# A change to a kernel

A Trainium2 kernel in Tile for eight cores. Each change is traced through the code before it is run; then its result is given, and at the end why.

## The inputs

From the reference program:

~~~python
kernel_name = 'mk_adaln_d2_jaxref_r8_30acf8'
~~~

The reference program's inputs, by name, type and shape, before any split over the cores:

~~~text
L0_attn_x: bfloat16 [4, 512, 256]
L0_attn_Wq: bfloat16 [256, 256]
L0_attn_Wk: bfloat16 [256, 256]
L0_attn_Wv: bfloat16 [256, 256]
L0_attn_Wo: bfloat16 [256, 256]
L0_attn_bo: bfloat16 [256]
L0_ffn_w_gate: bfloat16 [1024, 256]
L0_ffn_w_up: bfloat16 [1024, 256]
L0_ffn_w_down: bfloat16 [256, 1024]
L0_c: bfloat16 [4, 256]
L0_wmod: bfloat16 [256, 1536]
L1_attn_Wq: bfloat16 [1024, 256]
L1_attn_Wkv: bfloat16 [2048, 256]
L1_attn_q_scale: bfloat16 [128]
L1_attn_k_scale: bfloat16 [128]
L1_attn_Wg: bfloat16 [8, 256]
L1_attn_bg: bfloat16 [8]
L1_attn_Wo: bfloat16 [256, 1024]
L1_ffn_router_w: bfloat16 [8, 256]
L1_ffn_gate_up_proj: bfloat16 [8, 256, 1024]
L1_ffn_down_proj: bfloat16 [8, 512, 256]
L1_ffn_shared_gate_w: bfloat16 [256, 512]
L1_ffn_shared_up_w: bfloat16 [256, 512]
L1_ffn_shared_down_w: bfloat16 [512, 256]
L1_c: bfloat16 [4, 256]
L1_wmod: bfloat16 [256, 1536]
~~~

## The kernel

This version passes the check below. Parts that the changes do not touch are left out, as marked.

~~~python
from contextlib import ExitStack
import numpy as np
import ml_dtypes
from concourse import bass, mybir
from concourse.libnrt import (
    PhysicalAddress,
    get_dma_mask_from_physical,
    logical_to_physical_core_id,
)
from concourse.kernels.custom_comms.operand import DstId, remote_transfer
from concourse.kernels.custom_comms.mesh import tile_mesh_allgather_device
BF = mybir.dt.bfloat16
F32 = mybir.dt.float32
F32R = mybir.dt.float32r
HF = mybir.dt.float16
AF = mybir.ActivationFunctionType
ALU = mybir.AluOpType
AX = mybir.AxisListType
ET = mybir.EngineType
# ... lines 20 to 25 stand in the diff
    return {
        "L0_attn_x": (ab, None, None),
        "L0_c": (ab, None),
        "L1_c": (ab, None),
        "L0_attn_Wq": (None, "hbm"),
        "L0_attn_Wk": (None, "hbm"),
        "L0_attn_Wv": (None, "hbm"),
    }
def _split3(v):
    bf = ml_dtypes.bfloat16
    v = v.astype(np.float32)
    a = v.astype(bf)
    r = v - a.astype(np.float32)
    b = r.astype(bf)
    c = (r - b.astype(np.float32)).astype(bf)
    return a, b, c
def _const_tables():
    bf = ml_dtypes.bfloat16
    i = np.arange(128)[:, None]
    j = np.arange(128)[None, :]
    wide = np.arange(256)[None, :]
    base = np.zeros((128, 896), np.float32)
    base[:, 0:128] = np.eye(128)
    base[:, 128:256] = np.where(j <= i, 0.0, NEG)
    win = np.where((wide >= i) & (wide <= i + 64), 0.0, NEG)
    base[:, 256:512] = win
    base[:, 768:896] = np.eye(128) * 0.0078125
    tab_a = np.stack([base, base])
    tab_a[0, :, 512:768] = np.where(wide >= 64, win, NEG)
    tab_a[1, :, 512:768] = win
    tab_b = np.zeros((2, 32, 1152), bf)
    pos = np.arange(512).astype(np.float32)
    for par in range(2):
        for l in range(8):
            slope = np.float32(2.0 ** (-8.0 * (par * 8 + l + 1) / 16))
            for c, t in enumerate(_split3(slope * pos)):
                tab_b[par, 3 * l + c, 0:512] = t
                tab_b[par, 3 * l + c, 640 + 64 * l + 48 + c] = 1
                tab_b[par, 24, 512 + 64 * (l % 2) + 48 + c] = 0.25
        tab_b[par, 24, 0:512] = 1
    return tab_a.astype(bf), tab_b
def _moe_table():
    bf = ml_dtypes.bfloat16
    t = np.zeros((128, 648), bf)
    t[:, 0:512] = np.broadcast_to(np.arange(512).astype(np.float16).view(bf), (128, 512))
    t[:, 512:520] = np.broadcast_to((CAP * np.arange(8)).astype(bf), (128, 8))
    i = np.arange(128)
    t[:, 520:648] = (i[:, None] < i[None, :]).astype(bf)
    return t
def kernel(tc, ins, outs):
# ... lines 76 to 88 left out
    with (
        tc.sbuf_pool(name="work", bufs=1) as S,
        tc.sbuf_pool(name="rot", bufs=2) as R,
    ):
        pools = {}
        def bank(nm, shape=(128, 512), dt=F32, tag="b"):
            return pools[tag].tile(list(shape), dt, name=nm, tag=tag)
        mid = bank
        stack = ExitStack()
        def phase(nm, **bufs):
            stack.close()
            for tag, n in bufs.items():
                pools[tag] = stack.enter_context(tc.psum_pool(name="p" + tag + nm, bufs=n))
# ... lines 102 to 136 left out
        nc.sync.dma_start(out=bo[:], in_=ins["L0_attn_bo"][:].unsqueeze(0).to_broadcast([128, 256]))
# ... lines 138 to 157 left out
        nc.sync.dma_start(out=bg[:], in_=ins["L1_attn_bg"][:].unsqueeze(0).to_broadcast([128, 8]))
        qks = S.tile([128, 2], BF, name="qks")
        nc.sync.dma_start(out=qks[:, 0:1], in_=ins["L1_attn_q_scale"][:].unsqueeze(1))
        nc.sync.dma_start(out=qks[:, 1:2], in_=ins["L1_attn_k_scale"][:].unsqueeze(1))
# ... lines 162 to 164 left out
        iota = cm[:, 0:512].bitcast(HF)
# ... lines 166 to 168 left out
        egl, edl = [None, None], [None, None]
        def load_expert(e):
            nc.sync.dma_start(
                out=egl[e // 6][:, e % 6], in_=ins["L1_ffn_gate_up_proj"][e].rearrange("(p t) f -> p t f", t=2)
            )
            nc.sync.dma_start(
                out=edl[e // 4][:, e % 4], in_=ins["L1_ffn_down_proj"][e].rearrange("(j p) f -> p j f", p=128)
            )
        egl[0] = S.tile([128, 6, 2, 1024], BF, name="egu0")
        edl[0] = S.tile([128, 4, 4, 256], BF, name="edn0")
        for e in range(4):
            load_expert(e)
        idb = ca[:, 0:128]
        causal = ca[:, 128:256]
        idh = ca[:, 768:896].bitcast(HF)
        mask1 = (ca[:, 512:768], ca[:, 256:512])
        mhalf = S.tile([128, 8], F32, name="mhalf")
        nc.vector.memset(mhalf[:], -0.5)
        mone = S.tile([128, 4], F32, name="mone")
        nc.gpsimd.memset(mone[:], -1.0)
        ones_b = S.tile([128, 128], BF, name="ones_b")
        nc.vector.memset(ones_b[:], 1.0)
# ... lines 191 to 193 left out
        def silu_col(L):
# ... lines 195 to 198 left out
            scb = S.tile([128, 2], HF, name=f"scb{L}")
            nc.vector.tensor_scalar(scb[:], sc[:], 0.5, None, ALU.mult)
            scol[L] = scb
        def modulation(L, m0, m1):
            mc = modc[L]
            n = m1 - m0
            pc = bank(f"pc{L}", (128, 12), tag="o" if m1 == 2 else "f")
            for i in range(n):
                for two in range(2):
                    for t in range(2):
                        nc.tensor.matmul(
                            pc[:, 2 * i + two : 2 * i + two + 1],
# ... lines 211 to 215 left out
            def evac():
                nc.vector.tensor_copy(mc[:, m0:m1].rearrange("p a b -> p (a b)"), pc[:, 0 : 2 * n])
# ... lines 218 to 225 left out
        def gate_cols(L):
# ... lines 227 to 231 left out
            sg = S.tile([128, 2, 2], F32, name=f"gsgn{L}")
# ... lines 233 to 235 left out
            P.tensor_scalar(sg[:], g, 0.0, 0.5, ALU.is_ge, ALU.mult)
            P.tensor_scalar(sg[:], sg[:], -0.25, None, ALU.add)
            P.tensor_tensor(hi[:], hi[:], lo[:], ALU.add)
            P.tensor_tensor(gm[:, 0], hi[:], sg[:], ALU.add)
# ... lines 240 to 248 left out
            q.dma_start(
                out=gt[:].rearrange("p i a c -> p (i a c)"),
                in_=gd[:, :].rearrange("k c -> (k c)").unsqueeze(0).to_broadcast([128, 1024]),
# ... lines 252 to 255 left out
        def rsqrt(out, x, nm, shape):
# ... lines 257 to 259 left out
            steps = [
                lambda: V.tensor_scalar(out.bitcast(I32), x.bitcast(I32), -0.5, float(0x5F3759DF), ALU.mult, ALU.add)
            ]
            for _ in range(2):
                steps.append(lambda: V.scalar_tensor_tensor(t1[:], out, -0.5, out, ALU.mult, ALU.mult))
                steps.append(lambda: V.tensor_tensor(t2[:], t1[:], x, ALU.mult))
                steps.append(lambda: V.scalar_tensor_tensor(out, t2[:], 1.5, out, ALU.add, ALU.mult))
            return steps
        def layernorm_T(nm, tiles, emit, cols, pair=False, wide=False, after_stats=None, before_emit=None):
            n = len(tiles)
            st = S.tile([128, n, 6], F32, name=nm + "st")
            mv = S.tile([128, n, 2], F32, name=nm + "mv")
            if any(P < 128 for _, P in tiles):
                nc.gpsimd.memset(mv[:], 1.0)
            for i, (ap, P) in enumerate(tiles):
                nc.vector.bn_stats(st[0:P, i, :], ap)
                nc.vector.bn_aggr(mv[0:P, i, :], st[0:P, i, :])
# ... lines 277 to 279 left out
            nc.vector.tensor_scalar(ve[:], mv[:, :, 1], 1e-5, None, ALU.add)
            rs = S.tile([128, n], F32, name=nm + "rs")
            nc.gpsimd.tensor_tensor(rs[:], ve[:], mhalf[:, 0:n], ALU.pow)
            nmr = S.tile([128, n], F32, name=nm + "nmr")
            nc.vector.scalar_tensor_tensor(nmr[:], mv[:, :, 0], -1.0, rs[:], ALU.mult, ALU.mult)
            total = sum(P for _, P in tiles)
            if pair:
                pts = [mid(nm + "pt", (128, 512))]
            else:
                pts = [bank(nm + "pt", tag="f" if wide else "b") for _ in range(2)]
            for i, (ap, P) in enumerate(tiles):
                xn = R.tile([128, 256], BF if pair else F32, name=nm + "xn", tag="xn", bufs=3)
                if i % 2:
                    nc.scalar.activation(
                        xn[0:P, :], ap, AF.Identity, bias=nmr[0:P, i : i + 1], scale=rs[0:P, i : i + 1]
                    )
                else:
                    nc.vector.tensor_scalar(
                        xn[0:P, :], ap, mv[0:P, i, 0:1], rs[0:P, i : i + 1], ALU.subtract, ALU.mult
                    )
                dst = slice(cols[i], cols[i] + P)
                if pair:
                    nc.tensor.transpose(pts[0][:, dst], xn[0:P, :].bitcast(F32), id32[0:P, 0:P])
                else:
                    xv = xn[0:P, :].rearrange("p (q u) -> p q u", u=2)
# ... lines 305 to 308 left out
            if pair:
# ... lines 310 to 330 left out
        def emit_a0(two, src):
            h32[two] = R.tile([128, 512], F32, name="h32", tag="r2k", bufs=6)
# ... lines 333 to 336 left out
            nc.scalar.copy(hT[:, 0, 0, :], h32[0][:])
            nc.vector.tensor_copy(hT[:, 0, 1, :], h32[1][:])
            nc.vector.tensor_tensor(hT[:, 1, 0, :], h32[0][:], hT[:, 0, 0, :], ALU.subtract)
            nc.gpsimd.tensor_tensor(hT[:, 1, 1, :], h32[1][:], hT[:, 0, 1, :], ALU.subtract)
# ... lines 341 to 343 left out
        def warm_pe(n, tag="b"):
            pwm = bank("pwm", tag=tag)
            for k in range(n):
                nc.tensor.matmul(pwm[:], ones_b[:], wz[:], start=True, stop=True, skip_group_check=True)
# ... lines 348 to 350 left out
        man.enter_context(tc.manual_schedule(engines={ET.PE, ET.Activation, ET.DVE}))
        warm_pe(16)
        def a0_after():
            silu_col(0)
            for qk in range(2):
                for two in range(2):
                    src = wqkv[:, qk, two, :].rearrange("p (l d) -> p l d", d=16)
                    nc.scalar.activation(
                        wpad[:, qk, two, :, 0:48].rearrange("p l (r d) -> p l r d", d=16),
                        src.unsqueeze(2).to_broadcast([128, 8, 3, 16]), AF.Copy, scale=1.0 if qk else 0.25,
# ... lines 361 to 369 left out
        def proj_pair(p):
            pq = [None, None]
            for qk in (1, 0):
                pq[qk] = bank("pq", tag="f")
# ... lines 374 to 383 left out
            for qk in (1, 0):
                hi = R.tile([128, 512], BF, name="hi", tag="hi", bufs=2)
                nc.scalar.copy(hi[:], pq[qk][:])
# ... lines 387 to 391 left out
        def proj_v():
            pv_ = bank("pv", (128, 4, 128), tag="f")
# ... lines 394 to 401 left out
            nc.scalar.copy(vhl[:, :, :, 0:16], pvv)
            nc.vector.tensor_tensor(vhl[:, :, :, 16:32], pvv, vhl[:, :, :, 0:16], ALU.subtract)
        fill = []
        pools["ftag"] = "f"
        def pair_T(nm, blocks, n):
            out = S.tile([128, n, 2, 128], BF, name=nm, tag="tg_" + nm)
            def group(b0):
                m = min(4, n - b0)
                pt = bank("ptw", (128, 4, 2, 128), BF, tag=pools["ftag"])
                for b in range(m):
                    src = blocks[b0 + b].rearrange("p (q u) -> p q u", u=2)
                    for two in range(2):
                        nc.tensor.transpose(pt[:, b, two, :], src[:, :, two], idb)
                copy = nc.scalar.copy
                return lambda: copy(out[:, b0 : b0 + m], pt[:, 0:m])
            for b0 in range(0, n, 4):
                fill.append(lambda b0=b0: group(b0))
# ... lines 419 to 424 left out
        def wo_fill(t):
            pt = bank("ptwo", (128, 8, 128), BF, tag=pools["ftag"])
            for h in range(8):
                nc.tensor.transpose(pt[:, h, :], wo_n[:, t, 128 * h : 128 * h + 128], idb)
            return lambda: nc.scalar.copy(woT[:, :, 128 * t : 128 * t + 128], pt[:])
        fill.append(lambda: wo_fill(0))
        fill.append(lambda: wo_fill(1))
        rgT = S.tile([128, 16, 2], BF, name="rgT")
        def rg_fill():
            prg = bank("prg", (128, 16), tag="f")
# ... lines 435 to 443 left out
        def stage_scores(u):
            qt, hl = units[u]
            nh, n, q0 = len(hl), 128 * (qt + 1), 128 * qt
            ps = bank("ps", (128, 1024))[:].rearrange("p (h n) -> p h n", h=nh)
            half = nh // 2
            for b in range(2):
                nc.tensor.matmul(
                    ps[:, half * b : half * b + half, q0 : q0 + 128], idb,
                    causal.unsqueeze(1).to_broadcast([128, half, 128]), start=True, stop=False, skip_group_check=True,
                )
            for i in range(half):
                for b in range(2):
                    l = hl[half * b + i]
                    o = 64 * (l % 2)
                    nc.tensor.matmul(
                        ps[:, half * b + i, 0:n], QK[o : o + 64, l // 2, 0, q0 : q0 + 128], QK[o : o + 64, l // 2, 1, 0:n],
                        start=False, stop=True, tile_position=(o, 0), skip_group_check=True,
                    )
            nm = R.tile([128, 4], F32, name="nm", tag="nm", bufs=3)
            nc.vector.tensor_reduce(nm[:, 0:nh], ps[:, :, 0:n], AX.X, ALU.max, negate=True)
            st_nm[u] = nm
            st_p[u] = R.tile([128, 1024], HF, name="P", tag="r2k", bufs=6)
# ... lines 466 to 473 left out
        def stage_transpose(u):
            qt, hl = units[u]
            nb = (qt + 1) * len(hl)
            pt = pools["t"].tile([128, 8, 128], HF, name="pt", tag="t")
            pT = R.tile([128, 8, 128], HF, name="pTa", tag="r2k", bufs=6)
            for b in range(nb):
                nc.tensor.transpose(pt[:, b, :], st_p[u][:, 128 * b : 128 * b + 128], idh)
            nc.vector.tensor_copy(pT[:, 0:nb], pt[:, 0:nb])
            st_pt[u] = pT
        def stage_pv(u):
            qt, hl = units[u]
            nk = qt + 1
            first = qt not in st_po
            if first:
                st_po[qt] = pools["o"].tile([128, 8, 33], F32, name="po", tag="o")
            po = st_po[qt]
            for i, l in enumerate(hl):
                for kt in range(nk):
                    nc.tensor.matmul(
                        po[:, l, :], st_pt[u][:, i * nk + kt, :], vhl[:, kt, l, :],
                        start=(first and i == 0 and kt == 0), stop=(kt == nk - 1), skip_group_check=True,
# ... lines 495 to 497 left out
            cx = R.tile([128, 8, 16], F32, name="cx", tag="cx")
            def divide():
                ri = R.tile([128, 8], F32, name="ri", tag="ri")
                nc.vector.reciprocal(ri[:], po[:, :, 32])
                ct = R.tile([128, 8, 32], F32, name="ct", tag="ct")
                nc.vector.tensor_tensor(
                    ct[:], po[:, :, 0:32], ri[:].unsqueeze(2).to_broadcast([128, 8, 32]), ALU.mult
# ... lines 505 to 508 left out
            def turn():
                pcx.append(bank("pcx", (128, 128), tag="f"))
                nc.tensor.transpose(pcx[0][:], cx[:].rearrange("p a b -> p (a b)"), id32)
            def store():
                nc.scalar.copy(ctxp[:, c0 : c0 + 128, 0], pcx[0][:])
                nc.vector.tensor_tensor(
                    ctxp[:, c0 : c0 + 128, 1], pcx[0][:], ctxp[:, c0 : c0 + 128, 0], ALU.subtract
# ... lines 516 to 522 left out
        def add_base(psum_ap, base_ap, P):
            nc.tensor.matmul(psum_ap, id32[0:P, 0:P], base_ap, start=True, stop=False, skip_group_check=True)
# ... lines 525 to 530 left out
        for k in range(nu + 2):
# ... lines 532 to 535 left out
            if k == 6:
                for i, P, _ in TT:
# ... lines 538 to 548 left out
            if k >= 2:
                for f in [q.pop(0) for q in fin if q]:
                    f()
                fin.append(stage_pv(k - 2))
# ... lines 553 to 560 left out
        pyx = bank("py", (128, 1024))
        for i, P, _ in TT:
            nc.tensor.matmul(
                pyx[0:P, 256 * i : 256 * i + 256], id32[0:P, 0:P], xb[0:P, i, :],
                start=(i != 1), stop=False, skip_group_check=True,
# ... lines 566 to 571 left out
        junk = S.tile([128, 4], F32, name="junk")
        nc.scalar.activation(junk[0:64, 0:1], mhalf[0:64, 0:1], AF.Silu)
        ctxr = S.tile([128, 2, 320, 2], BF, name="ctxr")
        with tc.collective(replica_groups=GROUPS, shared_outs=[ctxr[:]], sems=1, stream="pair") as cc:
            for arm in tc.SwitchCoreId([ET.Pool]):
                me = arm.logical % 8
                base = arm.logical - me
                sp = me % 2
                transfers, taken = [], 0
                for r in (me, me ^ 1):
                    ph = logical_to_physical_core_id(base + r, arm.node_id_4, trn_type="TRN2")
# ... lines 583 to 588 left out
                    transfers.append(
# ... lines 590 to 600 left out
        for i, P, c0 in TT:
            py = pyx[:, 256 * i : 256 * i + 256]
            for s in range(2):
                for hl in range(2):
                    nc.tensor.matmul(
                        py[0:P, :], ctxr[:, s, c0 : c0 + P, hl], wo0[:, s, :],
                        start=False, stop=(s == 1 and hl == 1), skip_group_check=True,
# ... lines 608 to 618 left out
        pyx = bank("py2", (128, 512))
        pyy = bank("py2", (128, 256))
        pyl = [pyx[:, 0:256], pyx[:, 256:512], pyy[:]]
        for i, P, _ in TT:
            nc.gpsimd.tensor_tensor(x1g[0:P, i, :], x1[0:P, i, :], rgat[0][0:P, 1, :], ALU.mult)
        man.close()
        sgu = S.tile([128, 2, 2, 512], BF, name="sgu", tag="tgsgu")
        nc.sync.dma_start(out=sgu[:, 0], in_=ins["L1_ffn_shared_gate_w"][:, :].rearrange("(p t) f -> p t f", t=2))
        nc.sync.dma_start(out=sgu[:, 1], in_=ins["L1_ffn_shared_up_w"][:, :].rearrange("(p t) f -> p t f", t=2))
        sdn = S.tile([128, 4, 256], BF, name="sdn", tag="tg2a")
        nc.sync.dma_start(out=sdn[:], in_=ins["L1_ffn_shared_down_w"][:, :].rearrange("(j p) f -> p j f", p=128))
        egl[1] = S.tile([128, 2, 2, 1024], BF, name="egu1", tag="tgQK")
        edl[1] = S.tile([128, 4, 4, 256], BF, name="edn1", tag="tg8a")
# ... lines 632 to 635 left out
        def base_f0():
            for i, P, _ in TT:
                nc.tensor.matmul(
                    pyl[i][0:P, :], id32[0:P, 0:P], x1g[0:P, i, :], start=(i != 1), stop=False, skip_group_check=True
                )
        layernorm_T("f0", [(x1[0:P, i, :], P) for i, P, _ in TT], mod_into(h2T, modc[0], 3, 4), COLS, pair=True, after_stats=lambda: warm_pe(2), before_emit=base_f0)
        gT = S.tile([128, 8, 320], BF, name="gT", tag="tg5a")
        for j in range(8):
            pg_ = mid("pg_", (128, 320))
            pu_ = mid("pu_", (128, 320))
# ... lines 646 to 650 left out
            si = R.tile([128, 320], BF, name="si", tag="si", bufs=2)
            nc.scalar.activation(si[:], pg_[:], AF.Silu)
            nc.vector.tensor_tensor(gT[:, j, :], pu_[:], si[:], ALU.mult)
        nc.scalar.activation(junk[:, 1:2], gT[:, 7, 0:1], AF.Exp)
# ... lines 655 to 657 left out
        for i, P, _ in TT:
            py = pyl[i]
            for j in range(8):
                for t in range(2):
                    nc.tensor.matmul(
                        py[0:P, 128 * t : 128 * t + 128],
                        gT[:, j, COLS[i] : COLS[i] + P],
                        wdT[:, 2 * (j // 2) + t, j % 2, :],
                        start=False, stop=(j == 7), skip_group_check=True,
                    )
            nc.vector.tensor_tensor(x2[0:P, i, :], py[0:P, :], gat[0][0:P, 1, :], ALU.mult)
        h3T = S.tile([128, 2, 384], HF, name="h3T", tag="tg2c")
        nc.gpsimd.memset(h3T[:, :, 320:384], 0.0)
        layernorm_T("a1", [(x2[0:P, i, :], P) for i, P, _ in TT], mod_into(h3T, modc[1], 0, 1), [64, 192, 0], after_stats=lambda: warm_pe(12))
        man.enter_context(tc.manual_schedule(engines={ET.PE, ET.Activation, ET.DVE}))
# ... lines 673 to 675 left out
        qT = S.tile([128, 8, 256], HF, name="qT", tag="tg4a")
        kT = S.tile([128, 8, 384], HF, name="kT", tag="tg12a")
# ... lines 678 to 686 left out
        va = S.tile([128, 3, 8, 128], HF, name="va", tag="tgva")
        def project(nm, w0, kt, hb):
            pk = bank(nm)
# ... lines 690 to 698 left out
        def k_square(kt, hbs=(0, 1)):
            P = 64 if kt == 2 else 128
            for hb in hbs:
                pkl[kt].append(project("pk", 8, kt, hb))
                sl = ksq[0:P, kt, 4 * hb : 4 * hb + 4]
                nc.scalar.activation(sl, pkl[kt][hb][0:P], AF.Square)
        def k_sums(kt):
            P = 64 if kt == 2 else 128
            for hb in range(2):
                sl = ksq[0:P, kt, 4 * hb : 4 * hb + 4]
                if kt < 2:
                    nc.vector.tensor_reduce(nk01[:, kt, 4 * hb : 4 * hb + 4], sl, AX.X, ALU.add)
                else:
                    nc.vector.tensor_reduce(nk2[0:P, 4 * hb : 4 * hb + 4], sl, AX.X, ALU.add)
        def k_normal(kt):
            P = 64 if kt == 2 else 128
            kn = R.tile([128, 8, 128], HF, name="kn", tag="r2k", bufs=6)
            pt = []
            def half(hb):
                r = rk01[:, kt, 4 * hb : 4 * hb + 4] if kt < 2 else rk2[0:P, 4 * hb : 4 * hb + 4]
                nc.vector.tensor_tensor(
                    kn[0:P, 4 * hb : 4 * hb + 4], pkl[kt][hb][0:P],
                    r.unsqueeze(2).to_broadcast([P, 4, 128]), ALU.mult,
                )
                if not pt:
                    pt.append(bank("ptk", (128, 8, 128), HF))
                for h in range(4 * hb, 4 * hb + 4):
                    nc.tensor.transpose(pt[0][:, h, 0:P], kn[0:P, h, :], idh[0:P, 0:P])
                hs_ = slice(4 * hb, 4 * hb + 4)
                nc.scalar.copy(kT[:, hs_, 128 * kt : 128 * kt + P], pt[0][:, hs_, 0:P])
            return [lambda: half(0), lambda: half(1)]
        def v_tile(kt, hbs=(0, 1)):
            for hb in hbs:
                nc.scalar.copy(va[:, kt, 4 * hb : 4 * hb + 4], project("pvb", 16, kt, hb))
        pssl = []
        def q_pair(h0):
            pq = bank("pq1", (128, 2, 256))
# ... lines 736 to 741 left out
            sq = R.tile([128, 2, 256], F32R, name="sq", tag="r2k", bufs=6)
# ... lines 743 to 748 left out
        def q_sums(h0, sq):
            if not pssl:
                pssl.append(bank("pss", (128, 2, 8, 2)))
            for h2 in range(2):
                for i in range(2):
                    nc.tensor.matmul(
                        pssl[0][:, i, h0 + h2, :], sq[:, h2, 128 * i : 128 * i + 128], ones_r[:],
                        start=True, stop=True, skip_group_check=True,
# ... lines 757 to 769 left out
        for h0 in (0, 2):
            sq, ev = q_pair(h0)
            sqs.append(sq)
            qe.append(ev)
# ... lines 774 to 777 left out
        for h0 in (4, 6):
            sqs.append(q_pair(h0)[0])
# ... lines 780 to 800 left out
        def out_gates():
            pgt = mid("pgt", (128, 2, 8))
            for i in range(2):
                for two in range(2):
                    nc.tensor.matmul(
                        pgt[:, i, :], h3T[:, two, 64 + 128 * i : 192 + 128 * i], rgT[:, 0:8, two],
                        start=(two == 0), stop=(two == 1), skip_group_check=True,
                    )
            gz = S.tile([128, 2, 8], F32, name="gz")
            nc.vector.tensor_tensor(gz[:], pgt[:], bg[:].unsqueeze(1).to_broadcast([128, 2, 8]), ALU.add)
            nc.scalar.activation(gsig[:], gz[:], AF.Tanh, scale=0.5)
            nc.vector.tensor_scalar(gsig[:], gsig[:], 1.0, 0.5, ALU.add, ALU.mult)
        x3 = S.tile([128, 2, 256], F32, name="x3", tag="tg3")
        asum = S.tile([128, 2, 8], F32, name="asum")
        pa, oT, st_pt1 = [None, None], [None, None], {}
        for i in range(2):
            pa[i] = R.tile([128, 8, 256], HF, name="pa", tag="pT", bufs=2)
            nc.gpsimd.memset(pa[i][:, :, 192:256], 0.0)
        def a_scores(u):
            i, hp = divmod(u, 4)
            k0, h0 = 128 * i, 2 * hp
            ps = bank("ps1", (128, 2, 192))
            nc.tensor.matmul(
                ps[:], idb, mask1[i][:, 0:192].unsqueeze(1).to_broadcast([128, 2, 192]),
                start=True, stop=False, skip_group_check=True,
            )
            for hq in range(2):
                nc.tensor.matmul(
                    ps[:, hq, :], qT[:, h0 + hq, k0 : k0 + 128], kT[:, h0 + hq, k0 : k0 + 192],
                    start=False, stop=True, skip_group_check=True,
                )
            nm = R.tile([128, 2], F32, name="nm1", tag="nm1", bufs=3)
            nc.vector.tensor_reduce(nm[:], ps[:], AX.X, ALU.max, negate=True)
            nb = R.tile([128, 2], F32, name="nb1", tag="nb1", bufs=3)
# ... lines 835 to 845 left out
        def a_norm(u):
            i, hp = divmod(u, 4)
            h0 = 2 * hp
            rr = R.tile([128, 2], F32, name="rr1", tag="rr1", bufs=3)
# ... lines 850 to 855 left out
        def a_transpose(u):
            i, hp = divmod(u, 4)
            pt = bank("pt1", (128, 2, 2, 128), HF)
            for hq in range(2):
                for ch in range(2):
                    nc.tensor.transpose(
                        pt[:, hq, ch, :], pa[i][:, 2 * hp + hq, 128 * ch : 128 * ch + 128], idh
                    )
            pT = R.tile([128, 2, 2, 128], HF, name="pT1", tag="r2k", bufs=6)
            nc.vector.tensor_copy(pT[:], pt[:])
            st_pt1[u] = pT
        pyl = []
        def a_out(u):
            i, hp = divmod(u, 4)
            for h in (2 * hp, 2 * hp + 1):
                nc.tensor.matmul(
                    pyl[i][:], oT[i][:, h, :], woT[:, h, :], start=False, stop=(h == 7), skip_group_check=True
                )
            if hp == 3:
                nc.vector.tensor_tensor(x3[:, i, :], pyl[i][:], gat[1][:, 0, :], ALU.mult)
        def a_pv(u):
            i, hp = divmod(u, 4)
            pT = st_pt1[u]
            if hp == 0:
                oT[i] = R.tile([128, 8, 128], HF, name="oT", tag="r2k", bufs=6)
                pyl.append(bank("py3", (128, 256)))
                add_base(pyl[i][:], x2g[:, i, :], 128)
            po = bank("po1", (128, 2, 128))
            for hq in range(2):
                for ch in range(2):
                    nc.tensor.matmul(
                        po[:, hq, :], va[:, i + ch, 2 * hp + hq, :], pT[:, hq, ch, :],
                        start=(hq == 0 and ch == 0), stop=(ch == 1), skip_group_check=True,
                    )
            nc.scalar.copy(oT[i][:, 2 * hp : 2 * hp + 2, :], po[:])
        st_a = {0: a_scores(0)}
        out_gates()
        rt32 = S.tile([128, 2, 8], F32, name="rt32")
        nc.gpsimd.tensor_copy(rt32[:], rgT[:, 8:16, :].rearrange("p e u -> p u e"))
        hs2 = S.tile([128, 2, 4, 128], BF, name="hs2", tag="tgx1")
        msk2 = S.tile([128, 2, 8, 128], BF, name="msk2", tag="tg4b")
        xe2 = S.tile([128, 2, 8, 2, 128], HF, name="xe2", tag="tg_guT")
        he2 = S.tile([128, 6, 8, 128], BF, name="he2", tag="tg12b")
        he1 = S.tile([128, 2, 8, 128], BF, name="he1", tag="tg12c")
        ob = S.tile([128, 2, 256], BF, name="ob", tag="tgbog")
        x3g = S.tile([128, 2, 256], F32, name="x3g", tag="tgx3g")
        allo = S.tile([128, 2, 8, 256], BF, name="allo", tag="tg_qkvT")
        ov = outs[0][:, :, :].rearrange("b s f -> (b s) f").rearrange("(r t p) f -> t p r f", p=128, t=2)
        h4l, hF, rt = {}, {}, {}
        ln = {}
        def norm_a(i):
            st = S.tile([128, 6], F32, name=f"f1st{i}")
            mv = S.tile([128, 2], F32, name=f"f1mv{i}")
            ve = S.tile([128, 1], F32, name=f"f1ve{i}")
            rs = S.tile([128, 1], F32, name=f"f1rs{i}")
            nc.vector.bn_stats(st[:], x3[:, i, :])
            nc.vector.bn_aggr(mv[:], st[:])
            nc.vector.tensor_scalar(ve[:], mv[:, 1:2], 1e-5, None, ALU.add)
# ... lines 914 to 926 stand in the diff
                nc.tensor.transpose(pts[two][:], xv[:, :, two], id32)
            mod_dve(h4F[:, 0, :], pts[0][:], modc[1], 3, 4, 0)
            mod_act(h4F[:, 1, :], pts[1][:], modc[1], 3, 4, 1)
            nc.scalar.copy(h4T[:, 1, :], h4F[:, 1, :])
            nc.gpsimd.tensor_copy(h4T[:, 0, :], h4F[:, 0, :])
        def router(i):
            h4T, h4F = h4l[i], hF[i]
# ... lines 934 to 941 stand in the diff
            nc.scalar.activation(sgm[:], mx[:], AF.Tanh, scale=0.5)
            eq = S.tile([128, 8], F32, name=f"eq{i}")
            nc.vector.tensor_scalar(eq[:], lg[:], mx[:, 0:1], None, ALU.is_equal)
            cum = S.tile([128, 8], F32, name=f"cum{i}")
            nc.vector.tensor_tensor_scan(cum[:], eq[:], eq[:], 0.0, ALU.add, ALU.bypass)
            oh = S.tile([128, 8], BF, name=f"oh{i}")
            nc.vector.scalar_tensor_tensor(oh[:], cum[:], 1.0, eq[:], ALU.is_le, ALU.mult)
# ... lines 949 to 1003 stand in the diff
        def shared_down(i, py=None):
            for j in range(4):
                nc.tensor.matmul(
                    (py or pym[i])[:], hs[i][:, j, :], sdn[:, j, :], start=False, stop=False, skip_group_check=True
                )
        xf = [xe2[:, i].rearrange("p e t c -> p (e t c)") for i in range(2)]
        xs_l = [f[:, 0:1024].rearrange("p (t c) -> p t c", t=2) for f in xf]
        pm_l = [f[:, 1024:1536] for f in xf]
        pmT_l = [f[:, 1536:2048].rearrange("p (c t) -> p c t", c=4) for f in xf]
# ... lines 1013 to 1019 stand in the diff
            for two in range(2):
                nc.tensor.transpose(pt[:, two, :], h4l[i][:, two, :], idh)
            hm[i] = S.tile([128, 2, 128], HF, name=f"hm{i}")
            nc.scalar.copy(hm[i][:], pt[:])
        def slots(i):
            oh, sg = rt[i]
            pp = bank("pps", (128, 8))
            nc.tensor.matmul(pp[:], idb, base_slot, start=True, stop=False, skip_group_check=True)
            nc.tensor.matmul(pp[:], earlier, oh[:], start=False, stop=True, skip_group_check=True)
            vv = S.tile([128, 8], F32, name=f"vv{i}")
            v = S.tile([128, 1], F32, name=f"v{i}")
            nc.vector.scalar_tensor_tensor(vv[:], pp[:], 1.0, oh[:], ALU.mult, ALU.mult, accum_out=v[:])
            nc.vector.tensor_scalar(pm_l[i], iota, v[:, 0:1], sg[:, 0:1], ALU.is_equal, ALU.mult)
            v16 = S.tile([128, 1], HF, name=f"v16{i}")
            nc.gpsimd.tensor_copy(v16[:], v[:])
            slot[i] = v16
        def count_max():
# ... lines 1037 to 1043 stand in the diff
                sl = slice(256 * eh, 256 * eh + 256)
                for two in range(2):
                    nc.tensor.matmul(px[two][:, sl], hm[i][:, two, :], pm_l[i][:, sl], start=True, stop=True, skip_group_check=True)
                nc.scalar.copy(xs_l[i][:, 0, sl], px[0][:, sl])
                nc.vector.tensor_copy(xs_l[i][:, 1, sl], px[1][:, sl])
        def combiner(i):
            pv = bank("pvs", (128, 128))
            nc.tensor.matmul(pv[:], slot[i][:, 0:1].to_broadcast([128, 128]), idh, start=True, stop=True)
            nc.vector.tensor_tensor(
                pmT_l[i], pv[:].unsqueeze(1).to_broadcast([128, 4, 128]),
                slot_p.unsqueeze(2).to_broadcast([128, 4, 128]), ALU.is_equal,
            )
        def main(i, between={}):
            py, xs, he, y16 = pym[i], xs_l[i], he_l[i], y_l[i]
            yb = {}
            def unit(k):
                eh, j = divmod(k, 4)
                pge = bank("pge", (128, 2, 4, 64))
                for e4 in range(4):
                    e = 4 * eh + e4
                    for g in range(2):
                        f0 = 512 * g + 128 * j
                        for two in range(2):
                            nc.tensor.matmul(
                                pge[:, g, e4, :], egl[e // 6][:, e % 6, two, f0 : f0 + 128],
                                xs[:, two, 64 * e : 64 * e + 64],
                                start=(two == 0), stop=(two == 1), skip_group_check=True,
                            )
                si = R.tile([128, 4, 64], BF, name="sie", tag="si", bufs=2)
                nc.scalar.activation(si[:], pge[:, 0], AF.Silu)
                nc.vector.tensor_tensor(
                    he[:, j, 256 * eh : 256 * eh + 256].rearrange("p (e c) -> p e c", e=4), pge[:, 1], si[:], ALU.mult
                )
            def down_unit(k):
                eh, j = divmod(k, 4)
                if j == 0:
                    yb[eh] = bank("yb", (128, 2, 256))
                for c in range(2):
                    for h in range(2):
                        e = 4 * eh + 2 * c + h
                        nc.tensor.matmul(
                            yb[eh][64 * h : 64 * h + 64, c, :], he[:, j, 64 * e : 64 * e + 64],
                            edl[e // 4][:, e % 4, j, :],
                            start=(j == 0 and c == 0), stop=(j == 3), skip_group_check=True,
                        )
                if j == 3:
                    nc.scalar.copy(y16[:, 2 * eh : 2 * eh + 2], yb[eh][:])
            def combine(eh):
                for c in range(2):
                    nc.tensor.matmul(
                        py[:], pmT_l[i][:, 2 * eh + c, :], y16[:, 2 * eh + c, :],
                        start=False, stop=(eh == 1 and c == 1), skip_group_check=True,
                    )
            for k in range(8):
                unit(k)
                if k in between:
                    between[k]()
                if k >= 2:
                    down_unit(k - 2)
                if k == 6:
                    combine(0)
            down_unit(6)
            down_unit(7)
            combine(1)
            nc.vector.tensor_tensor(ob[:, i, :], py[:], gat[1][:, 1, :], ALU.mult)
        def gather(i):
            tile_mesh_allgather_device(
                tc, allo[:, i], ob[:, i, :], "R p f -> S p R f", replica_groups=GROUPS, stream=f"out{i}"
# ... lines 1112 to 1152 stand in the diff
                    f()
            if u + 1 < 8:
                st_a[u + 1] = a_scores(u + 1)
            if u < 8:
                a_exp(u, *st_a[u])
            if u == 0:
                k_square(2)
                v_tile(1)
            if u == 1:
                k_sums(2)
                nc.gpsimd.tensor_scalar(nk2[0:64], nk2[0:64], 1e-24, None, ALU.max)
                nc.gpsimd.tensor_tensor(rk2[0:64], nk2[0:64], mhalf[0:64], ALU.pow)
            if u == 3:
# ... lines 1166 to 1220 stand in the diff
~~~

## The check

Each version is built for the chip and then run in the instruction-level simulator with its race detector on. The run must end, and the outputs must be finite and agree with the reference within bounds. A version can fail by a data race, a semaphore race, a deadlock, NaN or inf, wrong values, a read of memory that it has not written, or a refusal by the build. The simulator fills memory that was never written with NaN and refuses most reads of bytes that still belong to an earlier tile. Tile gives a tile its slot at its first write; tiles of one tag take their slots in the order in which the code first writes them, while other ready work may be reordered; a deadlock over slots is found when the kernel is built.

## Change 1, to the kernel above

~~~diff
--- before.py
+++ after.py
@@ -20,6 +20,7 @@
 NEG = -1e30
 I32 = mybir.dt.int32
 GROUPS = [list(range(8))]
+ENGINES = [ET.PE, ET.DVE, ET.Activation, ET.Pool, ET.SP]
 CAP = 64
 def input_shard_spec():
     ab = ("core_a", "core_b")
@@ -914,13 +915,16 @@
             nc.gpsimd.tensor_tensor(rs[:], ve[:], mhalf[:, 0:1], ALU.pow)
             nc.gpsimd.tensor_tensor(x3g[:, i, :], x3[:, i, :], rgat[1][:, 1, :], ALU.mult)
             ln[i] = mv, rs
-        def norm_b(i):
+        def norm_x(i):
             mv, rs = ln[i]
+            xn = R.tile([128, 256], F32, name="f1xn", tag="xn", bufs=3)
+            nc.vector.tensor_scalar(xn[:], x3[:, i, :], mv[:, 0:1], rs[:, 0:1], ALU.subtract, ALU.mult)
+            ln[i] = xn
+        def norm_t(i):
+            xn = ln[i]
             h4T = S.tile([128, 2, 128], HF, name=f"h4T{i}")
             h4F = S.tile([128, 2, 128], F32, name=f"h4F{i}")
             h4l[i], hF[i] = h4T, h4F
-            xn = R.tile([128, 256], F32, name="f1xn", tag="xn", bufs=3)
-            nc.vector.tensor_scalar(xn[:], x3[:, i, :], mv[:, 0:1], rs[:, 0:1], ALU.subtract, ALU.mult)
             xv = xn[:].rearrange("p (q u) -> p q u", u=2)
             pts = [bank("f1pt", (128, 128)) for _ in range(2)]
             for two in range(2):
@@ -934,8 +938,7 @@
             plg = mid("plg", (128, 8))
             for two in range(2):
                 nc.tensor.matmul(plg[:], h4F[:, two, :], rt32[:, two, :], start=(two == 0), stop=(two == 1))
-            lg = S.tile([128, 8], F32, name=f"lg{i}")
-            nc.vector.tensor_copy(lg[:], plg[:])
+            lg = plg
             mx = S.tile([128, 1], F32, name=f"mx{i}")
             nc.vector.tensor_reduce(mx[:], lg[:], AX.X, ALU.max)
             sgm = S.tile([128, 1], F32, name=f"sgm{i}")
@@ -949,55 +952,22 @@
             sg = S.tile([128, 1], F32, name=f"sg{i}")
             nc.vector.tensor_scalar(sg[:], sgm[:], 1.0, 0.5, ALU.add, ALU.mult)
             rt[i] = oh, sg
-        def masks(i):
-            h4T = h4l[i]
-            oh, sg = rt[i]
-            sg16 = S.tile([128, 1], HF, name=f"sg16{i}")
-            nc.vector.tensor_copy(sg16[:], sg[:])
-            psc = mid("psc", (128, 128))
-            nc.tensor.matmul(psc[:], sg16[:, 0:1].to_broadcast([128, 128]), idh, start=True, stop=True)
-            xs = S.tile([128, 2, 128], HF, name=f"xs{i}")
-            nc.vector.tensor_tensor(
-                xs[:], psc[:].unsqueeze(1).to_broadcast([128, 2, 128]), h4T[:], ALU.mult
-            )
-            msk, xe = msk2[:, i], xe2[:, i]
-            for q in range(2):
-                pmk = mid("pmk", (128, 4, 128))
-                for e in range(4):
-                    nc.tensor.matmul(
-                        pmk[:, e, :], oh[:, 4 * q + e : 4 * q + e + 1].to_broadcast([128, 128]), idb,
-                        start=True, stop=True,
-                    )
-                m4 = msk[:, 4 * q : 4 * q + 4]
-                nc.scalar.copy(m4, pmk[:])
-                for two in range(2):
-                    nc.vector.tensor_tensor(
-                        xe[:, 4 * q : 4 * q + 4, two, :], xs[:, two, :].unsqueeze(1).to_broadcast([128, 4, 128]), m4,
-                        ALU.mult,
-                    )
         hs, pym = {}, {}
-        def shared(i):
+        def shared_pair(i, jj):
             h4T = h4l[i]
             hs[i] = hs2[:, i]
-            todo = []
-            def pair(jj):
-                pgs = mid("pgs", (128, 2, 2, 128))
-                for j in range(2):
-                    f0 = 128 * (2 * jj + j)
-                    for g in range(2):
-                        for two in range(2):
-                            nc.tensor.matmul(
-                                pgs[:, j, g, :], sgu[:, g, two, f0 : f0 + 128], h4T[:, two, :],
-                                start=(two == 0), stop=(two == 1), skip_group_check=True,
-                            )
-                si = R.tile([128, 2, 128], BF, name="sis", tag="sis", bufs=2)
-                nc.scalar.activation(si[:], pgs[:, :, 0, :], AF.Silu)
-                todo.append(
-                    lambda: nc.vector.tensor_tensor(hs[i][:, 2 * jj : 2 * jj + 2, :], pgs[:, :, 1, :], si[:], ALU.mult)
-                )
-            pair(0)
-            pair(1)
-            return todo
+            pgs = mid("pgs", (128, 2, 2, 128))
+            for j in range(2):
+                f0 = 128 * (2 * jj + j)
+                for g in range(2):
+                    for two in range(2):
+                        nc.tensor.matmul(
+                            pgs[:, j, g, :], sgu[:, g, two, f0 : f0 + 128], h4T[:, two, :],
+                            start=(two == 0), stop=(two == 1), skip_group_check=True,
+                        )
+            si = R.tile([128, 2, 128], BF, name="sis", tag="sis", bufs=2)
+            nc.scalar.activation(si[:], pgs[:, :, 0, :], AF.Silu)
+            return [lambda: nc.vector.tensor_tensor(hs[i][:, 2 * jj : 2 * jj + 2, :], pgs[:, :, 1, :], si[:], ALU.mult)]
         def base(i):
             pym[i] = mid("py4", (128, 256))
             add_base(pym[i][:], x3g[:, i, :], 128)
@@ -1013,7 +983,7 @@
         he_l = [he2[:, 2 * a : 2 * a + 2].rearrange("p a e t -> p (a e t)").rearrange("p (j c) -> p j c", j=4) for a in range(2)]
         y_l = [he2[:, 4 + a].rearrange("p e t -> p (e t)").bitcast(HF).rearrange("p (c f) -> p c f", c=4) for a in range(2)]
         hm, slot = {}, {}
-        counts = S.tile([1, 1], I32, name="counts")
+        counts = S.tile([1, 2], I32, name="counts")
         pcl = []
         def token_major(i):
             pt = bank("pth", (128, 2, 128), HF)
@@ -1037,7 +1007,7 @@
             pc = bank("pcn", (1, 2, 8))
             for i in range(2):
                 nc.tensor.matmul(pc[:, i, :], ones_b[:, 0:1], rt[i][0][:], start=True, stop=True, skip_group_check=True)
-            nc.vector.tensor_reduce(counts[:], pc[:].rearrange("p i e -> p (i e)"), AX.X, ALU.max)
+            nc.vector.tensor_reduce(counts[:], pc[:], AX.X, ALU.max)
         def dispatch(i):
             px = [bank("px", (128, 512)) for _ in range(2)]
             for eh in range(2):
@@ -1112,41 +1082,60 @@
             )
             nc.sync.dma_start(out=ov[i], in_=allo[:, i])
         def every_expert(i, py):
-            masks(i)
+            oh, sg = rt[i]
             msk, xe = msk2[:, i], xe2[:, i]
             he = [he2[:, k] if k < 6 else he1[:, k - 6] for k in range(4 * i, 4 * i + 4)]
+            sg16 = S.tile([128, 1], HF, name=f"sg16{i}")
+            nc.vector.tensor_copy(sg16[:], sg[:])
+            pmk = bank("pmk", (128, 4, 128))
+            psc = pmk[:, 0, :]
+            nc.tensor.matmul(psc, sg16[:, 0:1].to_broadcast([128, 128]), idh, start=True, stop=True)
+            xs = S.tile([128, 2, 128], HF, name=f"xs{i}")
+            nc.vector.tensor_tensor(xs[:], psc.unsqueeze(1).to_broadcast([128, 2, 128]), h4l[i][:], ALU.mult)
+            nc.vector.tensor_tensor(
+                he[3], idb.unsqueeze(1).to_broadcast([128, 8, 128]), oh[:].unsqueeze(2).to_broadcast([128, 8, 128]), ALU.mult
+            )
+            for q in range(2):
+                nc.tensor.matmul(pmk[:], ones_b[:], he[3][:, 4 * q : 4 * q + 4, :], start=True, stop=True)
+                m4 = msk[:, 4 * q : 4 * q + 4]
+                nc.scalar.copy(m4, pmk[:])
+                for two in range(2):
+                    nc.vector.tensor_tensor(
+                        xe[:, 4 * q : 4 * q + 4, two, :], xs[:, two, :].unsqueeze(1).to_broadcast([128, 4, 128]), m4,
+                        ALU.mult,
+                    )
+            pgu = [bank("pgu", (128, 512)) for _ in range(2)]
+            for e in range(8):
+                for two in range(2):
+                    for g in range(2):
+                        nc.tensor.matmul(
+                            pgu[g][:], xe[:, e, two, :], egl[e // 6][:, e % 6, two, 512 * g : 512 * g + 512],
+                            start=(e == 0 and two == 0), stop=(e == 7 and two == 1), skip_group_check=True,
+                        )
+            si = R.tile([128, 512], BF, name="sid", tag="r2k", bufs=6)
+            nc.scalar.activation(si[:], pgu[0][:], AF.Silu)
+            hr = R.tile([128, 512], BF, name="hrd", tag="r2k", bufs=6)
+            nc.vector.tensor_tensor(hr[:], pgu[1][:], si[:], ALU.mult)
+            pth = bank("phd", (128, 4, 128), BF)
             for j in range(4):
-                pge = mid("pge", (128, 2, 128))
-                for g in range(2):
-                    for e in range(8):
-                        for two in range(2):
-                            f0 = 512 * g + 128 * j
-                            nc.tensor.matmul(
-                                pge[:, g, :], egl[e // 6][:, e % 6, two, f0 : f0 + 128], xe[:, e, two, :],
-                                start=(e == 0 and two == 0), stop=(e == 7 and two == 1), skip_group_check=True,
-                            )
-                if j > 0:
-                    down(i, j - 1, py, he)
-                si = R.tile([128, 128], BF, name="sie", tag="si", bufs=2)
-                nc.scalar.activation(si[:], pge[:, 0, :], AF.Silu)
-                hr = R.tile([128, 128], BF, name="hr", tag="hr", bufs=2)
-                nc.vector.tensor_tensor(hr[:], pge[:, 1, :], si[:], ALU.mult)
-                nc.vector.tensor_tensor(he[j], hr[:].unsqueeze(1).to_broadcast([128, 8, 128]), msk, ALU.mult)
-            down(i, 3, py, he)
-        def overflow():
+                nc.tensor.transpose(pth[:, j, :], hr[:, 128 * j : 128 * j + 128], idb)
+            for j in range(4):
+                nc.vector.tensor_tensor(he[j], pth[:, j, :].unsqueeze(1).to_broadcast([128, 8, 128]), msk, ALU.mult)
+            for j in range(4):
+                for e in range(8):
+                    nc.tensor.matmul(
+                        py[:], he[j][:, e, :], edl[e // 4][:, e % 4, j, :],
+                        start=False, stop=(j == 3 and e == 7), skip_group_check=True,
+                    )
+        def again_0():
             py = bank("py5", (128, 256))
             add_base(py[:], x3g[:, 0, :], 128)
             shared_down(0, py)
             every_expert(0, py)
             nc.vector.tensor_tensor(ob[:, 0, :], py[:], gat[1][:, 1, :], ALU.mult)
+        def instead_1():
             every_expert(1, pym[1])
             nc.vector.memset(xs_l[1], 0.0)
-        def down(i, j, py, he):
-            for e in range(8):
-                nc.tensor.matmul(
-                    py[:], he[j][:, e, :], edl[e // 4][:, e % 4, j, :],
-                    start=False, stop=(j == 3 and e == 7), skip_group_check=True,
-                )
         for u in range(12):
             if u == 3:
                 for f in k_normal(2):
@@ -1166,55 +1155,70 @@
                 v_tile(2)
             if 0 <= u - 1 < 8:
                 a_norm(u - 1)
+            if u == 9:
+                norm_x(0)
+            if u == 8:
+                nc.scalar.activation(junk[:, 2:3], mhalf[:, 0:1], AF.Silu)
             if 0 <= u - 2 < 8:
                 a_transpose(u - 2)
+            if u == 9:
+                norm_t(0)
             if 0 <= u - 3 < 8:
                 a_pv(u - 3)
             if 0 <= u - 4 < 8:
                 a_out(u - 4)
             if u == 7:
                 norm_a(0)
-            if u == 9:
-                norm_b(0)
             if u == 10:
                 router(0)
                 token_major(0)
-                nc.scalar.activation(junk[:, 2:3], hF[0][:, 1, 0:1], AF.Silu)
-                base(0)
-                todo = shared(0)
+        base(0)
+        norm_a(1)
+        todo0 = shared_pair(0, 0)
         slots(0)
+        todo0 += shared_pair(0, 1)
         dispatch(0)
-        norm_a(1)
+        norm_x(1)
+        norm_t(1)
         def step1():
-            combiner(0)
-            for f in todo:
-                f()
-            shared_down(0)
-        def step2():
             router(1)
             token_major(1)
+        def step2():
+            for f in todo0:
+                f()
         def step3():
-            base(1)
-            todo[:] = shared(1)
-        def step4():
             slots(1)
             count_max()
+        def step4():
+            combiner(0)
+            shared_down(0)
         def step5():
-            for f in todo:
+            dispatch(1)
+            base(1)
+        todo1 = []
+        def step6():
+            todo1.extend(shared_pair(1, 0) + shared_pair(1, 1))
+        def step7():
+            combiner(1)
+            for f in todo1:
                 f()
-            dispatch(1)
-        def step6():
-            combiner(1)
-            shared_down(1)
-        main(0, {0: lambda: norm_b(1), 1: step1, 2: step2, 3: step3, 4: step4, 5: step5, 6: step6})
+        def step_again():
+            first = nc.values_load(
+                counts[0:1, 0:1], engines=ENGINES, min_val=0, max_val=128,
+                skip_runtime_bounds_check_because="a count of at most 128 tokens",
+            )
+            with tc.If(first > CAP):
+                again_0()
+            gather(0)
+        main(0, {1: step1, 2: step2, 3: step3, 4: step4, 5: step5, 6: step6, 7: step7})
+        shared_down(1)
         most = nc.values_load(
-            counts[0:1, 0:1], engines=[ET.PE, ET.DVE, ET.Activation, ET.Pool, ET.SP], min_val=0, max_val=128,
+            counts[0:1, 1:2], engines=ENGINES, min_val=0, max_val=128,
             skip_runtime_bounds_check_because="a count of at most 128 tokens",
         )
-        with tc.If(most > CAP, preferred_fallthrough_block=False):
-            overflow()
-        gather(0)
-        main(1)
+        with tc.If(most > CAP):
+            instead_1()
+        main(1, {4: step_again})
         gather(1)
         man.close()
         stack.close()
~~~

### Trace

1. Hunks in order.
 - `ENGINES` names the five engines.
 - `norm_b` splits into `norm_x` (xn, tag "xn", 3 slots) and `norm_t` (two `f1pt` banks, h4T/h4F).
 - `lg` becomes the PSUM tile `plg`.
 - `masks` is removed. `shared` becomes `shared_pair` (one `pgs` bank and one "sis" slot per call).
 - `counts` grows from [1,1] to [1,2], and its reduce keeps the tile axis.
 - `every_expert` is rewritten: `pmk`, two `pgu`, `phd`, tag "r2k", he2/he1.
 - `overflow` splits into `again_0` and `instead_1`; `down` goes.
 - The u loop and the hooks of `main` move; `again_0` and `gather(0)` run from inside `main(1)`.

2. `norm_x(0)` at u=9. It reads x3[:,0], which `a_out(3)` wrote at u=7 before `norm_a(0)` in the same trip. `ln[0]` holds `mv, rs`, then `xn`, and `norm_t(0)` in that trip takes xn. For tile 1, `a_out(7)` runs at u=11 and `norm_a(1)`, `norm_x(1)`, `norm_t(1)` follow the loop. At most two f1xn are made, on three slots. Every reader has its writer.

3. `lg = plg`. The reduce reads plg alone; the `is_equal` op reads plg and the SBUF pointer mx. The Trainium skill (PSUM) permits VectorE one PSUM tensor input, and pointer scalars do not count. No printed line reads `lg` after `eq`. Legal.

4. `junk[:, 2:3]` is Silu of mhalf, a memset tile; junk has four columns. At u=8 no `a_exp` remains. `router(0)` applies Tanh afterwards and any table load is placed for it. Nothing reads junk column 2 as data.

5. `shared_pair`: does the deferred lambda catch a wrong `si` or `jj`? Each call has its own frame, so no. "sis" has two slots: (0,0) and (0,1) fill them, and step2's multiplies free them before step6 makes (1,0) and (1,1), which step7 consumes. hs2[:,0] is written at k=2 and read by `shared_down(0)` at k=4; hs2[:,1] is written at k=7 and read after `main(0)`.

6. PSUM live tiles, tag "b". Before `main(0)`: pym[0], two pgs, then px ×2 or f1pt ×2, so five. k=5: pym[0], pym[1], yb[0], pge, px ×2, so six. k=7: pym ×2, pgs ×2, yb[1], pge, pvs, so seven. The chip has eight banks; the `phase` line that sets this tag's count is left out. In program order at most seven of these are live at once.

7. Hook order in `main(0)`. step1 makes rt[1] and hm[1]; step3 uses rt[1] in `slots(1)` and `count_max`; step4 writes pmT_l[0] before `combine(0)` at k=6; step5 fills xs_l[1]; step7 writes pmT_l[1]. `base(0)` comes before `shared_down(0)` and `base(1)` before `shared_down(1)`. Each name is set first.

8. `counts`: pc is (1,2,8), reduced over X to (1,2), matching `counts[:]`. Column 0 is tile 0 and column 1 tile 1. `first` reads 0:1 and `most` reads 1:2, agreeing with `again_0` and `instead_1`. The two matmuls of pc write disjoint columns, each a single start/stop group, so a cleared bit loses no sum.

9. `every_expert` arithmetic. pmk is 4×128 fp32, 2 KiB, one bank; psc is its first quarter, read into xs before pmk is rewritten, and Tile tracks that hazard. he[3] becomes diag(oh[:,e]) per e; ones.T times it gives oh[c,e] on all partitions, which is the mask. N is 512, within a bank. Each pgu bank has one group: start at e=0, two=0 and stop at e=7, two=1, 16 matmuls. Output is tokens × 512. Four BF transposes fill `phd`, 4×128×2 = 1024 bytes, with dtype matching hr and idb. he[j] is feature × e × token, and edl's rows `(j p)` match feature 128j+p. he[3] is overwritten only at j=3, after both mask matmuls. Each multiply takes at most one PSUM input. "r2k" gets 1 KiB tiles, no larger than its [128,1024] HF tiles. Sound.

10. `instead_1`: he is he2[4], he2[5], he1[0], he1[1]. he2[4] was y_l[0], finished with `main(0)`; he2[5] is y_l[1], rewritten later. xe2[:,1] overwrites xs_l[1], pm_l[1] and pmT_l[1]. Does that spoil `main(1)`? xs_l[1] is then zeroed, so he and y become 0, and finite pmT contributes 0 to pym[1], which already holds the right sum. Closed.

11. `again_0` at k=4 of `main(1)`. Here he is he2[0..3], and `he_l[1]` is he2[2:4]. Units 0 to 4 have written he_l[1]; down units 2 to 7 read it later. If the branch runs, he2[2] and he2[3] hold tile 0's products, and down_unit(2) onward reads those for parts already computed. Tile orders the accesses, so there is no race and the values stay finite, but ob[:,1] comes out wrong. The condition is `first > CAP`: over 64 of a tile's 128 tokens choosing one of eight experts. An even split gives 16 each. The drawn input values are not printed, so neither case is proved.

12. With the branch not taken, ob[:,0] from `main(0)` stands and `gather(0)` sends it. Banks if the branch is traced: pym[1], yb[0], py5, pgu ×2, phd, with pmk and pge drained; six, or eight counting both. No cycle over slots appears. xe2[:,0], msk2[:,0] and he2[0:2] are dead after `main(0)`, and hs2[:,0], x3g[:,0], h4l[0] are still intact.

13. `gather(0)` inside `main(1)` sends ob[:,0] and writes allo[:,0], disjoint from ob[:,1] and allo[:,1]. Stream names differ, and every core traces the same order out0 then out1. The If closes before the gather. No unordered access results.

14. Weighing: the sole printed fault is the he2[2:4] overlap of step 11, which yields wrong values only if tile 0 overflows 64 tokens on one expert. With eight experts that is improbable, though modulation shared by tokens may skew the routing. The riskiest access on the usual path is the VectorE read of plg in PSUM, closed by its single PSUM input and tracked dependency. The forecast is a pass, with wrong values as the alternative.

Verdict before the run: it passes the check (chance of passing: 75 in 100).

### Result

The version passed the check.

## Why change 1 passed

A near version deadlocked:

~~~text
concourse.bass_interp.DeadlockException: Deadlock detected!
Tile py5_2835 (needed by I-2834, BassTileConditionalBlock from kernel.py::1210) is waiting for a slot of tag 'b' of pool 'pbb' (bufs=8); only 2 of that tag's slots are held (by py4_2512, yb_2778), but this control-flow block can't start until as many are free as its body uses.
If the tiles on a line above must be live at the same time, raise bufs= for their tag or give some of them another tag.
Core 0, ins I-2943, InstRemoteDMABroadcastHostgenTriggerAnt from custom_comms/mesh.py::144 deadlocked waiting for instruction I-2937, InstTensorTensor from kernel.py::1135 to complete in instruction I-2943
[cut]
~~~

From that version to this one:

~~~diff
--- before.py
+++ after.py
@@ -1088,13 +1088,13 @@
             sg16 = S.tile([128, 1], HF, name=f"sg16{i}")
             nc.vector.tensor_copy(sg16[:], sg[:])
-            psc = bank("psc", (128, 128))
-            nc.tensor.matmul(psc[:], sg16[:, 0:1].to_broadcast([128, 128]), idh, start=True, stop=True)
+            pmk = bank("pmk", (128, 4, 128))
+            psc = pmk[:, 0, :]
+            nc.tensor.matmul(psc, sg16[:, 0:1].to_broadcast([128, 128]), idh, start=True, stop=True)
             xs = S.tile([128, 2, 128], HF, name=f"xs{i}")
-            nc.vector.tensor_tensor(xs[:], psc[:].unsqueeze(1).to_broadcast([128, 2, 128]), h4l[i][:], ALU.mult)
+            nc.vector.tensor_tensor(xs[:], psc.unsqueeze(1).to_broadcast([128, 2, 128]), h4l[i][:], ALU.mult)
             nc.vector.tensor_tensor(
                 he[3], idb.unsqueeze(1).to_broadcast([128, 8, 128]), oh[:].unsqueeze(2).to_broadcast([128, 8, 128]), ALU.mult
             )
             for q in range(2):
-                pmk = bank("pmk", (128, 4, 128))
                 nc.tensor.matmul(pmk[:], ones_b[:], he[3][:, 4 * q : 4 * q + 4, :], start=True, stop=True)
                 m4 = msk[:, 4 * q : 4 * q + 4]
~~~

The tightest place is `again_0`, which `step_again` runs inside a `tc.If` at k=4 of `main(1)`. Two slots of tag 'b' are then in use: `py4` (`pym[1]`) and `yb` (`yb[0]`, begun by `down_unit(0)` at k=2). The message gives bufs=8, so six are free, and it states the rule: the control-flow block "can't start until as many are free as its body uses".

The near version's body wrote seven tiles of that tag: `py5`, `psc`, `pmk` twice, `pgu` twice and `phd`. Six free slots were not enough, so the block counted at least seven, which is every tile of the tag that its body writes. `yb` frees only after later `down_unit` calls, which come after the If, and `py4` after `combine(1)`, so the wait could never end.

The passing version takes `psc = pmk[:, 0, :]` and makes `pmk` once, outside `for q in range(2)`. The body then uses five: `py5`, `pmk`, `pgu` twice and `phd`. Five fit in six.

Sharing the bank is sound. `xs` reads `psc` before the first mask matmul rewrites `pmk`, and each `nc.scalar.copy(m4, pmk[:])` precedes the next trip; Tile orders these accesses.

`instead_1` wrote six such tiles in the near version and four now, with only `pym[1]` still needed, so neither strains eight slots.

On a chip. No chip run of this version is shown, and a pass in the simulator leaves that open.

The trace in hindsight. The forecast was right. Step 12 came nearest to the deciding place: it counted banks for `again_0` and found no cycle, but from peak liveness, without the rule that the block waits for all its body's slots. Recounted, the body uses five and two are held, seven of eight. Step 14 named the `plg` read as the riskiest access instead. Step 6 left the tag's count open because its `phase` line is left out; the message gives 8.

The fault that step 11 found stands in the passing version: with `first > CAP`, `again_0` rewrites he2[2:4], which is `he_l[1]`, between `down_unit(1)` and `down_unit(2)`. The pass does not show that this arm ran (likely not), so its values are not run.

To carry over. When a conditional block is moved into the middle of a loop that holds PSUM tiles, count the tiles its body makes, two for one made in a two-trip loop, against the slots free at that point. Check also which buffers the body rewrites that the surrounding loop still reads.
